# A change to a kernel

A Trainium2 kernel in raw Bass. Each change is traced through the code before it is run; then its result is given, and at the end why.

## The inputs

From the reference program:

~~~python
kernel_name = 'mk_vit_tower_d1_tok_img768_r4_859951'
~~~

The reference program's inputs, by name, type and shape:

~~~text
x: float32 [16, 3, 112, 112]
L0_tok_conv_w: float32 [192, 3, 16, 16]
L0_tok_conv_b: float32 [192]
L0_tok_pos_table: float32 [1024, 192]
L0_attn_W_Q: float32 [12, 192, 64]
L0_attn_b_Q: float32 [12, 64]
L0_attn_W_K: float32 [12, 192, 64]
L0_attn_b_K: float32 [12, 64]
L0_attn_W_V: float32 [12, 192, 64]
L0_attn_b_V: float32 [12, 64]
L0_attn_W_O: float32 [12, 64, 192]
L0_attn_b_O: float32 [192]
L0_ffn_gate_w: float32 [8, 192]
L0_ffn_w13: float32 [8, 1024, 192]
L0_ffn_w2: float32 [8, 192, 512]
L0_ffn_norm_w: float32 [8, 192]
~~~

## The kernel

This version passes the check below. Parts that the changes do not touch are left out, as marked.

~~~python
from contextlib import ExitStack
import numpy as np
import concourse.bass as bass
from concourse import mybir
IMAGES, CHANNELS, SIDE, PATCH = 16, 3, 112, 16
PER_SIDE = SIDE // PATCH
TOK = PER_SIDE * PER_SIDE
D = 192
DA, DR = 128, 64
HEADS, DH = 12, 64
QKV = HEADS * DH
HP = HEADS // 2
EXPERTS, TOPK, HID = 8, 2, 512
N = IMAGES * TOK
CAP = -(-5 * TOPK * N // (4 * EXPERTS))
GRID = 32
PT = 2 * TOK
PAIRS = IMAGES // 2
PH = 4
SLOT = 64
EVEN = TOK + 1
KC = CHANNELS * PATCH * PATCH // 128
STRIDE = 256
EROWS = (CAP + 1) // 2
EC = 2 * EROWS
JT = HID // 128
XW = D + 4
FAR = float(1 << 20)
LN_EPS, RMS_EPS = 1e-5, 1e-6
IGNORE = -100000.0
def vit_block(nc, patches, conv_w, w_qkv, w_o, w13, w2, by_column, by_row, before, blank, out):
    f32, f32r, bf16, u32 = mybir.dt.float32, mybir.dt.float32r, mybir.dt.bfloat16, mybir.dt.uint32
    ALU, ACT, AX = mybir.AluOpType, mybir.ActivationFunctionType, mybir.AxisListType
    slots = nc.dram_tensor("slots", [EXPERTS * STRIDE, XW], f32, kind="Internal").ap()
    with ExitStack() as ctx:
        def sb(name, shape, dt=f32):
            return ctx.enter_context(nc.sbuf_tensor(name, shape, dt))
        def sem(name):
            return ctx.enter_context(nc.semaphore(name))
# ... lines 40 to 45 left out
        bq, bk, bv = (columns[:, 128 + w * HP:128 + (w + 1) * HP] for w in range(3))
        gatew = columns[0:D // 2, 128 + 3 * HP:128 + 3 * HP + 2 * EXPERTS].rearrange("q (c e) -> q c e", c=2)
        mask = columns[:, 128 + 3 * HP + 2 * EXPERTS:]
        rowwise = sb("rowwise", [PT, 3 * D + TOPK * EXPERTS + PAIRS])
        posb, convb, bo = (rowwise[:, w * D:(w + 1) * D] for w in range(3))
        eno = rowwise[:, 3 * D:3 * D + TOPK * EXPERTS].rearrange("q (k e) -> q k e", k=TOPK)
        tno = rowwise[:, 3 * D + TOPK * EXPERTS:]
        earlier = sb("earlier", [PT, PT], bf16)
        ones = sb("ones", [PT, PT], bf16)
        mhalf = sb("mhalf", [PT, 1])
# ... lines 56 to 61 left out
        qT = sb("qT", [128, HP, PH, 2, SLOT])
        kB = sb("kB", [128, HP, PH, 2, 2, TOK])
# ... lines 64 to 87 left out
        row = sb("row", [PT, 2, TOPK, XW])
# ... lines 89 to 104 left out
        base = sb("base", [PT, 2, D])
        W13 = 2 * HID
        RAW = 2 * W13 + 2
        raw13 = [raw[:, j * RAW:(j + 1) * RAW] for j in range(2)]
        wo = raw[:, 0:HP * D].rearrange("q (c d) -> q c d", c=HP)
        wsp = wqkv[:].rearrange("q w s c n -> q (w s c n)")[:, 0:8 * W13].rearrange("q (j s c n) -> q j s c n", j=2, s=2, c=2)
        meta = sb("meta", [EROWS, EXPERTS, 2, 2])
        cwe = sb("cwe", [EROWS, 2, 2])
        toke = sb("toke", [EROWS, 2, 2], u32)
        zeA = sb("zeA", [128, 2, 2, EC], f32r)
        zeR = sb("zeR", [128, 2, EC], f32r)
        xflat = xp[:].rearrange("p a c t -> p (a c t)")
        w2s = xflat[:, 0:2 * JT * D].rearrange("p (j t d) -> p j t d", j=2, t=JT)
        xe = xflat[:, 2 * JT * D:2 * JT * D + 4 * XW].rearrange("p (j r d) -> p j r d", j=2, r=2)
        vflat = v[:].rearrange("p a n -> p (a n)")
        hT = vflat[:, 0:2 * JT * EC].rearrange("p (j t n) -> p j t n", j=2, t=JT)
        sg = vflat[:, 2 * JT * EC:2 * JT * EC + 4 * EC].rearrange("p (k n) -> p k n", k=4)
        ye = qT[:].rearrange("p a b c d -> p (a b c d)")[:, 0:4 * D].rearrange("p (j r d) -> p j r d", j=2, r=2)
        ps = ctx.enter_context(nc.psum_tensor("ps", [128, 8, 512], f32))
        ld_columns, ld_rowwise, ld_before, ld_wo, zeroed = (sem(x) for x in ("ld_columns", "ld_rowwise", "ld_before", "ld_wo", "zeroed"))
        ld_conv = [sem(f"ld_conv{j}") for j in range(2)]
        ld_x = [sem(f"ld_x{p}") for p in range(PH)]
        ld_qkv = [sem(f"ld_qkv{w}") for w in range(3)]
        ld_w = [sem(f"ld_w{j}") for j in range(2)]
        ld_d = [sem(f"ld_d{j}") for j in range(2)]
        ld_e = [sem(f"ld_e{j}") for j in range(2)]
# ... lines 131 to 140 left out
        y2T_ready, ssq_ready, rrms_ready, row_ready = (sem(x) for x in ("y2T_ready", "ssq_ready", "rrms_ready", "row_ready"))
# ... lines 142 to 145 left out
        based = [sem(f"based{a}") for a in range(2)]
        dve_seq, pool_seq = sem("dve_seq"), sem("pool_seq")
        et_done, gu_done, down_done = sem("et_done"), sem("gu_done"), sem("down_done")
        zehi_ready, zelo_ready, sg_ready, hT_ready = (sem(x) for x in ("zehi_ready", "zelo_ready", "sg_ready", "hT_ready"))
        ehi_ready, elo_ready, meta_ready, toke_ready, ye_ready = (sem(x) for x in ("ehi_ready", "elo_ready", "meta_ready", "toke_ready", "ye_ready"))
        added = [[sem(f"added{j}{r}") for r in range(2)] for j in range(2)]
        flushed = sem("flushed")
        held = sem("held")
        BIAS = 2
        counted = (et_done, gu_done, down_done, zehi_ready, zelo_ready, sg_ready, hT_ready, ehi_ready, elo_ready,
                   meta_ready, toke_ready, ye_ready, flushed)
        def at(per_expert, m, c, more=0):
            return 2 * per_expert * m + (BIAS + per_expert * c + more)
        CA = KC // 2
        FIRST, LAST = range(PH), range(PH, PAIRS)
        block = ctx.enter_context(nc.Block())
        def conv_bank(p):
            return PH + p if p < PH else 6
        def yt_bank(p):
            return p if p < PH else 7 if p < PAIRS - 2 else p % 2
        STEPS = range(-2, PAIRS + 2)
        def in_pairs(p):
            return 0 <= p < PAIRS
        def embedded(s):
            return (s + PH + 2,) if -2 <= s < 2 else ()
        @block.sync
        def _(sp):
            def load_w13(e, j):
                sp.dma_start(raw13[j], w13[e]).then_inc(ld_w[j], 16)
            def load_w2(e, j):
                sp.dma_start(w2s[:, j], w2[e]).then_inc(ld_d[j], 16)
            def load_slots(e, j):
                sp.dma_start(xe[:, j], slots[bass.ds(e * STRIDE, STRIDE), :].rearrange("(p two) d -> p two d", two=2)).then_inc(ld_e[j], 16)
            sp.dma_start(convw[:, 0:CA], conv_w[:, 0:CA]).then_inc(ld_conv[0], 16)
            sp.dma_start(xp[:, 0], patches[0]).then_inc(ld_x[0], 16)
            sp.dma_start(convw[:, CA:KC], conv_w[:, CA:KC]).then_inc(ld_conv[1], 16)
            for p in FIRST[1:]:
                sp.dma_start(xp[:, p], patches[p]).then_inc(ld_x[p], 16)
            for w in range(3):
                sp.dma_start(raw[:, w * 2 * QKV:(w + 1) * 2 * QKV], w_qkv[w]).then_inc(ld_qkv[w], 16)
            for c in counted:
                sp.sem_inc(c, BIAS)
            for p in FIRST:
                sp.wait_ge(conv_done, p + 1)
                sp.dma_start(xp[:, p], patches[PH + p]).then_inc(ld_x[p], 16)
            sp.wait_ge(wlo_ready, 1)
            sp.dma_start(wo, w_o).then_inc(ld_wo, 16)
            for e in range(EXPERTS):
                sp.dma_start(slots[e * STRIDE:(e + 1) * STRIDE, :], blank).then_inc(zeroed, 16)
            sp.dma_start(out[N:N + STRIDE, :], blank[:, 0:D]).then_inc(zeroed, 16)
            sp.wait_ge(wlo_ready, 3)
            sp.wait_ge(wo_ready, 1)
            sp.wait_ge(bo_done, 1)
            for j in range(2):
                load_w13(j, j)
            sp.wait_ge(conv_done, PAIRS)
            for j in range(2):
                load_w2(j, j)
            for p in range(PAIRS):
                sp.wait_ge(base_ready, p + 1)
                sp.dma_start(out[p * PT:(p + 1) * PT, :], base[:, p % 2, :]).then_inc(based[p % 2], 16)
            for a in range(2):
                for k in range(TOPK):
                    sp.wait_ge(scattered[a][k], 16 * PAIRS // 2)
            load_slots(0, 0)
            load_slots(1, 1)
            def reload(m, c, j):
                sp.wait_ge(elo_ready, at(1, m, c + 1))
                sp.wait_ge(zelo_ready, at(1, m, c + 1))
                load_w13(2 * m + c + 2, j)
                sp.wait_ge(et_done, at(1, m, c + 1))
                sp.wait_ge(meta_ready, at(1, m, c + 1))
                load_slots(2 * m + c + 2, j)
            def reload_w2(m, c, j):
                sp.wait_ge(down_done, at(2, m, c + 1))
                load_w2(2 * m + c + 2, j)
            reload(0, 0, 0)
            reload(0, 1, 1)
            with sp.Fori(0, EXPERTS // 2 - 2) as m:
                for j in range(2):
                    reload(m, 2 + j, j)
                    reload_w2(m, j, j)
            for j in range(2):
                reload_w2(EXPERTS // 2 - 2, j, j)
        @block.tensor
        def _(pe):
            mm = nc.tensor.matmul
# ... lines 233 to 286 left out
                    def tokens(t):
                        return t.rearrange("p a (i s) -> p (a i) s", i=2)[:, :, 0:EVEN]
# ... lines 289 to 361 left out
            def keep_busy(n, bank):
                for _ in range(n):
                    mm(ps[:, bank, :], filler[:, 0:128], filler[:], start=True, stop=True)
# ... lines 365 to 411 left out
            def transpose_x(e, j):
                for r in range(2):
                    c = r * EROWS
                    nc.tensor.transpose(ps[:, j, c:c + EROWS], xe[0:EROWS, j, r, 0:DA], ident[0:EROWS, 0:EROWS])
                    last = nc.tensor.transpose(ps[0:DR, j, EC + c:EC + c + EROWS], xe[0:EROWS, j, r, DA:D], ident[0:EROWS, 0:EROWS])
                last.then_inc(et_done, 1)
            def gate_up(m, c, j):
                pe.wait_ge(zehi_ready, at(1, m, c + 1))
                pe.wait_ge(elo_ready, at(1, m, c + 1))
                for jt in range(JT):
                    if c:
                        pe.wait_ge(hT_ready, at(JT, m, c, jt - 3))
                    for u in range(2):
                        o = ps[:, 2 + jt, u * EC:(u + 1) * EC]
                        w = slice(u * HID + 128 * jt, u * HID + 128 * (jt + 1))
                        mm(o, wsp[:, j, 0, 0, w], zeA[:, j, 0, :], start=True, stop=False)
                        mm(o, wsp[:, j, 1, 0, w], zeA[:, j, 0, :], start=False, stop=False)
                        if jt == 0 and u == 0:
                            pe.wait_ge(zelo_ready, at(1, m, c + 1))
                        mm(o, wsp[:, j, 0, 0, w], zeA[:, j, 1, :], start=False, stop=False)
                        mm(o, wsp[:, j, 0, 1, w], zeR[:, j, :], start=False, stop=False)
                        last = mm(o, wsp[:, j, 1, 1, w], zeR[:, j, :], start=False, stop=True)
                    last.then_inc(gu_done, 1)
            def down(m, c, j):
                pe.wait_ge(hT_ready, at(JT, m, c + 1))
                pe.wait_ge(ld_d[j], 16 * (m + 1))
                for r in range(2):
                    pe.wait_ge(ye_ready, at(2, m, c - 1, r + 1))
                    for jt in range(JT):
                        last = mm(ps[0:EROWS, 6 + r, 0:D], hT[:, j, jt, r * EROWS:(r + 1) * EROWS], w2s[:, j, jt, :],
                                  start=(jt == 0), stop=(jt == JT - 1))
                    last.then_inc(down_done, 1)
            for j in range(2):
                pe.wait_ge(ld_e[j], 16)
                transpose_x(j, j)
            keep_busy(4, 2)
            gate_up(0, 0, 0)
            with pe.Fori(0, EXPERTS // 2 - 1) as m:
                for j in range(2):
                    gate_up(m, 1 + j, 1 - j)
                    pe.wait_ge(ld_e[j], 16 * (m + 2))
                    pe.wait_ge(zelo_ready, at(1, m, 1 + j))
                    transpose_x(2 * m + 2 + j, j)
                    down(m, j, j)
            gate_up(EXPERTS // 2 - 1, 1, 1)
            for j in range(2):
                down(EXPERTS // 2 - 1, j, j)
        @block.scalar
        def _(act):
            A = nc.scalar.activation
            act.dma_start(columns[:], by_column).then_inc(ld_columns, 16)
            act.dma_start(rowwise[:], by_row).then_inc(ld_rowwise, 16)
            act.dma_start(earlier[:], before).then_inc(ld_before, 16)
            def y_hi(p):
                act.wait_ge(yt_done, p + 1)
                q, bank = p % PH, yt_bank(p)
                A(yA[:, 0, q, :].rearrange("q (i s) -> q i s", i=2)[:, :, 0:TOK], ps[:, bank, 0:PT].rearrange("q (i t) -> q i t", i=2), ACT.Copy)
                A(yR[0:DR, q, :].rearrange("q (i s) -> q i s", i=2)[:, :, 0:TOK], ps[0:DR, bank, 128:128 + PT].rearrange("q (i t) -> q i t", i=2),
                  ACT.Copy).then_inc(yhi_ready, 1)
            def queries_keys(half, some):
                for n in some:
                    w, hp = n // HP, n % HP
# ... lines 474 to 481 left out
            def split_qkv(w):
                act.wait_ge(ld_qkv[w], 16)
                A(wqkv[:, w, 0].rearrange("q c n -> q (c n)"), raw[:, 2 * QKV * w:2 * QKV * (w + 1)], ACT.Copy).then_inc(whi_ready, 1)
# ... lines 485 to 499 left out
            def exponentials(p):
                act.wait_ge(sx_ready, p + 1)
                if p >= 2:
                    act.wait_ge(pt_done, p - 1)
                A(prob[:, p % 2, :, 0:TOK], sm[:, p % 2], ACT.Exp).then_inc(exp_ready, 1)
            def values(p):
                act.wait_ge(v_done, p + 1)
                A(v[:, p % PH, :].rearrange("r (j n) -> r j n", j=2), ps[:, 2:4, 0:384], ACT.Copy).then_inc(v_ready, 1)
# ... lines 508 to 517 left out
            def rows(p):
                act.wait_ge(rrms_ready, p + 1)
                if p == 0:
                    act.wait_ge(ld_rowwise, 16)
                if p >= 2:
                    for k in range(TOPK):
                        act.wait_ge(scattered[p % 2][k], 16 * (p // 2))
                A(row[:, p % 2, :, 0:D], y2[:, p % PH, None, :].to_broadcast([PT, TOPK, D]), ACT.Copy, scale=rrms[:, p % 2:p % 2 + 1])
                A(row[:, p % 2, :, D + 1:D + 2], tno[:, p:p + 1, None].to_broadcast([PT, TOPK, 1]), ACT.Copy).then_inc(row_ready, 1)
            def transposed_y2(p):
                act.wait_ge(y2t_done, p + 1)
                if p >= 1:
                    act.wait_ge(lg_done, p)
                A(y2T[:], ps[0:D // 2, 7, 0:2 * PT].rearrange("q (c t) -> q c t", c=2), ACT.Copy).then_inc(y2T_ready, 1)
            split_qkv(0)
            act.wait_ge(y_zeroed, 1)
# ... lines 534 to 545 left out
            for s in STEPS:
# ... lines 547 to 568 left out
                if s == PH - 2:
                    queries_keys(1, range(2 * HP))
                    exponentials(s + 2)
            def split_hi(j, c):
                A(wsp[:, j, 0, c, :], raw13[j][:, c * W13:(c + 1) * W13], ACT.Copy).then_inc(ehi_ready, 1)
            def x_hi(m, c, j):
                act.wait_ge(et_done, at(1, m, c + 1))
                A(zeA[:, j, 0, :], ps[:, j, 0:EC], ACT.Copy, scale=raw13[j][:, 2 * W13:2 * W13 + 1])
                A(zeR[0:DR, j, :], ps[0:DR, j, EC:2 * EC], ACT.Copy, scale=raw13[j][0:DR, 2 * W13 + 1:2 * W13 + 2]).then_inc(zehi_ready, 1)
            def silu(m, c, jt):
                act.wait_ge(gu_done, at(JT, m, c, jt + 1))
                if c:
                    act.wait_ge(hT_ready, at(JT, m, c, jt - 3))
                A(sg[:, jt, :], ps[:, 2 + jt, 0:EC], ACT.Silu).then_inc(sg_ready, 1)
            def weigh(m, c, j):
                act.wait_ge(toke_ready, at(1, m, c + 1))
                act.wait_ge(flushed, at(1, m, c - 1))
                for r in range(2):
                    act.wait_ge(down_done, at(2, m, c, r + 1))
                    A(ye[0:EROWS, j, r, :], ps[0:EROWS, 6 + r, 0:D], ACT.Copy, scale=cwe[:, j, r:r + 1]).then_inc(ye_ready, 1)
            for j in range(2):
                act.wait_ge(ld_w[j], 16)
                for c in range(2):
                    split_hi(j, c)
            for j in range(2):
                x_hi(0, j, j)
            for jt in range(JT):
                silu(0, 0, jt)
            with act.Fori(0, EXPERTS // 2 - 1) as m:
                for j in range(2):
                    for jt in range(JT):
                        silu(m, 1 + j, jt)
                        if jt == 0:
                            act.wait_ge(ld_w[j], 16 * (m + 2))
                        if jt < 2:
                            split_hi(j, jt)
                    x_hi(m, 2 + j, j)
                    weigh(m, j, j)
            for jt in range(JT):
                silu(EXPERTS // 2 - 1, 1, jt)
            for j in range(2):
                weigh(EXPERTS // 2 - 1, j, j)
        @block.gpsimd
        def _(pool):
            P = nc.gpsimd
# ... lines 614 to 630 left out
            def norm(p):
                a = slice(p % 2, p % 2 + 1)
                pool.wait_ge(mv_ready, p + 1)
                power(rstd[:, a], ve[:, a], mv[:, p % 2, 1:2], 1.0, LN_EPS).then_inc(rstd_ready, 1)
            def biased(p):
                pool.wait_ge(y_ready, p + 1)
                pool.wait_ge(bo_ready, 1)
                P.tensor_tensor(h[:, p, :], h[:, p, :], bo[:], ALU.add).then_inc(hb_ready, 1)
            def shift(p):
                pool.wait_ge(smax_ready, p + 1)
                P.tensor_tensor(sm[:, p % 2], sm[:, p % 2], smax[:, p % 2, :, None].to_broadcast([128, HEADS, TOK]), ALU.subtract).then_inc(sx_ready, 1)
            def scatter(p):
                pool.wait_ge(row_ready, p + 1)
                pool.wait_ge(slot_ready, p + 1)
                if p == 0:
                    pool.wait_ge(zeroed, 16 * (EXPERTS + 1))
                for k in range(TOPK):
                    P.indirect_dma_start(slots, bass.IndirectOffsetOnAxis(slot[:, p % PH, k:k + 1], 0), row[:, p % 2, k, :], None,
                                         bounds_check=EXPERTS * STRIDE - 1, oob_is_err=False).then_inc(scattered[p % 2][k], 16)
            for p in FIRST:
                norm(p)
            for s in STEPS:
# ... lines 653 to 658 left out
                if in_pairs(s - 1):
                    a = slice((s - 1) % 2, (s - 1) % 2 + 1)
                    pool.wait_ge(mv2_ready, s)
                    power(rstd2[:, a], ve2[:, a], mv2[:, (s - 1) % 2, 1:2], 1.0, LN_EPS).then_inc(rstd2_ready, 1)
                    pool.wait_ge(ssq_ready, s)
                    power(rrms[:, a], msq[:, a], ssq[:, a], 1.0 / D, RMS_EPS / 4).then_inc(rrms_ready, 1)
                if in_pairs(s - 2):
                    pool.wait_ge(before_done, s - 1)
                    P.tensor_tensor(seen[:], seen[:], both[:, s % 2, :], ALU.add).then_inc(seen_ready, 1)
                    scatter(s - 2)
                if s == PH - 2:
                    shift(s + 2)
            for a in range(2):
                pool.wait_ge(based[a], 16 * PAIRS // 2)
            pool.wait_ge(zeroed, 16 * (EXPERTS + 1))
            with pool.Fori(0, EXPERTS // 2) as m:
                for j in range(2):
                    for r in range(2):
                        pool.wait_ge(ye_ready, at(2, m, j, r + 1))
                        pool.sem_inc(held, 1)
                        P.indirect_dma_start(out, bass.IndirectOffsetOnAxis(toke[:, j, r:r + 1], 0), ye[0:EROWS, j, r, :], None,
                                             bounds_check=N + STRIDE - 1, oob_is_err=True, compute_op=ALU.add).then_inc(added[j][r], 16)
                    for r in range(2):
                        pool.wait_ge(added[j][r], 16 * (m + 1))
                    pool.sem_inc(flushed, 1)
        @block.vector
        def _(dve):
            V = nc.vector
            n = 0
            def mark(ins):
                nonlocal n
                n += 1
                ins.then_inc(dve_seq, 1)
                return n
            def then(ins):
                dve.wait_ge(dve_seq, mark(ins))
            def embed(p):
# ... lines 696 to 708 left out
                def two(t):
                    return t.rearrange("q (i s) -> q i s", i=2)
# ... lines 711 to 713 left out
            def keys(half, some):
                for hp in some:
                    m = HP + hp
                    dve.wait_ge(qk_done, 2 * HP * half + m + 1)
                    o = ps[DH:128, (0, 1, 4, 5)[m % 4], 0:2 * PH * EVEN].rearrange("q (s t) -> q s t", t=EVEN)
                    V.tensor_scalar(kB[DH:128, hp].rearrange("q p i a t -> q (p i) a t")[:, :, 1, :], o[:, :, 0:TOK], bk[DH:128, hp:hp + 1], None,
                                    ALU.add).then_inc(k1_ready, 1)
            def soften(p):
                a = p % 2
                dve.wait_ge(s_done, p + 1)
                if p >= 2:
                    dve.wait_ge(exp_ready, p - 1)
                for b in range(2):
                    last = V.scalar_tensor_tensor(sm[:, a, 6 * b:6 * b + 6, :], ps[:, b, 0:3 * PT].rearrange("q (h t) -> q h t", t=TOK), DH ** -0.5,
                                                  mask[:, None, :].to_broadcast([128, 6, TOK]), ALU.mult, ALU.add)
                last.then_inc(sm_ready, 1)
                dve.wait_ge(sm_ready, p + 1)
                V.reduce_max(smax[:, a, :], sm[:, a], AX.X).then_inc(smax_ready, 1)
# ... lines 732 to 737 left out
            def outputs_lo(p):
                dve.wait_ge(zhi_ready, p + 1)
                V.tensor_tensor(zs[:, p % 2, 1].rearrange("q (b h) t -> q b (h t)", b=2), ps[:, 4:6, 0:3 * PT],
                                zs[:, p % 2, 0].rearrange("q (b h) t -> q b (h t)", b=2).bitcast(f32), ALU.subtract).then_inc(z_ready, 1)
            def norm2(p):
                dve.wait_ge(rstd2_ready, p + 1)
                V.tensor_scalar(y2[:, p % PH, :], h2[:, p % PH, :], mv2[:, p % 2, 0:1], rstd2[:, p % 2:p % 2 + 1], ALU.subtract, ALU.mult).then_inc(y2_ready, 1)
# ... lines 745 to 866 left out
                if s == PH - 2:
                    keys(1, range(HP))
                    soften(s + 2)
            def split_lo(m, c, j, half):
                dve.wait_ge(ehi_ready, at(2, m, c, half + 1))
                last = V.tensor_tensor(wsp[:, j, 1, half, :], raw13[j][:, half * W13:(half + 1) * W13], wsp[:, j, 0, half, :].bitcast(f32), ALU.subtract)
                if half:
                    last.then_inc(elo_ready, 1)
            def x_lo(m, c, j):
                dve.wait_ge(ld_e[j], 16 * (m + 1 + c // 2))
                dve.sem_inc(held, 1)
                V.tensor_copy(meta[:, 2 * m + c, :, :], xe[0:EROWS, j, :, D:D + 2]).then_inc(meta_ready, 1)
                dve.wait_ge(zehi_ready, at(1, m, c + 1))
                V.scalar_tensor_tensor(zeA[:, j, 1, :], ps[:, j, 0:EC], raw13[j][:, 2 * W13:2 * W13 + 1], zeA[:, j, 0, :].bitcast(f32), ALU.mult, ALU.subtract)
                V.scalar_tensor_tensor(zeR[DR:128, j, :], ps[0:DR, j, EC:2 * EC], raw13[j][0:DR, 2 * W13 + 1:2 * W13 + 2], zeR[0:DR, j, :].bitcast(f32),
                                       ALU.mult, ALU.subtract).then_inc(zelo_ready, 1)
            def gated(m, c, j, jt):
                dve.wait_ge(sg_ready, at(JT, m, c, jt + 1))
                V.tensor_tensor(hT[:, j, jt, :], sg[:, jt, :], ps[:, 2 + jt, EC:2 * EC], ALU.mult).then_inc(hT_ready, 1)
            def numbers(m, c, j):
                dve.wait_ge(ye_ready, at(2, m, c - 1))
                dve.wait_ge(flushed, at(1, m, c - 1))
                dve.sem_inc(held, 1)
                V.tensor_copy(cwe[:, j, :], meta[:, 2 * m + c, :, 0])
                V.tensor_copy(toke[:, j, :], meta[:, 2 * m + c, :, 1]).then_inc(toke_ready, 1)
            for j in range(2):
                for half in range(2):
                    split_lo(0, j, j, half)
            for j in range(2):
                x_lo(0, j, j)
            for jt in range(JT):
                gated(0, 0, 0, jt)
            with dve.Fori(0, EXPERTS // 2 - 1) as m:
                for j in range(2):
                    for jt in range(JT):
                        gated(m, 1 + j, 1 - j, jt)
                        if jt < 2:
                            split_lo(m, 2 + j, j, jt)
                    numbers(m, j, j)
                    x_lo(m, 2 + j, j)
            for jt in range(JT):
                gated(EXPERTS // 2 - 1, 1, 1, jt)
            for j in range(2):
                numbers(EXPERTS // 2 - 1, j, j)
def kernel(x, L0_tok_conv_w, L0_tok_conv_b, L0_tok_pos_table, L0_attn_W_Q, L0_attn_b_Q, L0_attn_W_K, L0_attn_b_K,
           L0_attn_W_V, L0_attn_b_V, L0_attn_W_O, L0_attn_b_O, L0_ffn_gate_w, L0_ffn_w13, L0_ffn_w2, L0_ffn_norm_w):
    import concourse.bacc as bacc
    from concourse.bass_utils import run_bass_kernel_spmd
    A = np.asarray
    px = A(x).reshape(PAIRS, 2, CHANNELS, PER_SIDE, PATCH, PER_SIDE, PATCH).transpose(0, 2, 4, 6, 1, 3, 5)
    px = px.reshape(PAIRS, KC, 128, PT).transpose(0, 2, 1, 3)
    cell = np.arange(PER_SIDE) * GRID // PER_SIDE
    ids = (cell[:, None] * GRID + cell).reshape(-1)
    pos = A(L0_tok_pos_table)[np.concatenate([ids, ids])]
    def rows(a):
        return np.broadcast_to(A(a).reshape(1, -1), (PT, A(a).size))
    def parts(w):
        return np.concatenate([w[:DA], np.concatenate([w[DA:], w[DA:]])], axis=1)
    def qkv(w):
        return parts(A(w).transpose(1, 0, 2).reshape(D, QKV))
    def head_bias(b):
        return A(b).reshape(HP, 128).T
    w13 = [np.concatenate([parts(A(L0_ffn_w13)[e].T), parts(A(L0_ffn_norm_w)[e][:, None])], axis=1) for e in range(EXPERTS)]
    blank = np.zeros((STRIDE, XW), np.float32)
    blank[:, D + 1] = N + np.arange(STRIDE)
    causal = np.zeros((128, TOK), np.float32)
    tri = np.where(np.arange(TOK)[:, None] >= np.arange(TOK), 0.0, IGNORE)
    causal[0:TOK], causal[SLOT:SLOT + TOK] = tri, tri
    gate = np.zeros((128, 2 * EXPERTS), np.float32)
    gate[0:D // 2] = A(L0_ffn_gate_w).T.reshape(2, D // 2, EXPERTS).transpose(1, 0, 2).reshape(D // 2, 2 * EXPERTS)
    arrays = {
        "patches": px,
        "conv_w": A(L0_tok_conv_w).reshape(D, KC, 128).transpose(2, 1, 0),
        "w_qkv": np.stack([qkv(L0_attn_W_Q), qkv(L0_attn_W_K), qkv(L0_attn_W_V)]),
        "w_o": A(L0_attn_W_O).reshape(HP, 128, D).transpose(1, 0, 2),
        "w13": np.stack(w13),
        "w2": A(L0_ffn_w2).transpose(0, 2, 1).reshape(EXPERTS, JT, 128, D).transpose(0, 2, 1, 3),
        "by_column": np.concatenate([np.eye(128, dtype=np.float32), head_bias(L0_attn_b_Q), head_bias(L0_attn_b_K), head_bias(L0_attn_b_V), gate, causal], axis=1),
        "by_row": np.concatenate([pos, rows(L0_tok_conv_b), rows(L0_attn_b_O), rows(np.tile(np.arange(EXPERTS, dtype=np.float32), TOPK)),
                                  np.arange(N, dtype=np.float32).reshape(PAIRS, PT).T], axis=1),
        "before": np.triu(np.ones((PT, PT), np.float32), 1).astype(mybir.dt.np(mybir.dt.bfloat16)),
        "blank": blank,
    }
    nc = bacc.Bacc("TRN2", target_bir_lowering=False, num_devices=1)
    feed, args = {}, []
    for name, a in arrays.items():
        feed[name] = np.ascontiguousarray(a)
        args.append(nc.dram_tensor(name, feed[name].shape, mybir.dt.from_np(feed[name].dtype), kind="ExternalInput").ap())
    out = nc.dram_tensor("out", (N + STRIDE, D), mybir.dt.float32, kind="ExternalOutput").ap()
    vit_block(nc, *args, out)
    got = run_bass_kernel_spmd(nc, [feed], core_ids=[0])
    return got.results[0]["out"][:N].reshape(IMAGES, TOK, D)
~~~

## The check

Each version is built for the chip and then run in the instruction-level simulator with its race detector on. The run must end, and the outputs must be finite and agree with the reference within bounds. A version can fail by a data race, a semaphore race, a deadlock, NaN or inf, wrong values, a read of memory that it has not written, or a refusal by the build. The simulator fills memory that was never written with NaN and refuses most reads of bytes that still belong to an earlier tile.

## Change 1, to the kernel above

~~~diff
--- before.py
+++ after.py
@@ -25,13 +25,18 @@
 EC = 2 * EROWS
 JT = HID // 128
 XW = D + 4
+LAID = 112
+PER = N // LAID
+HALVES = ((0, 4 * D), (4 * D, PER * D))
 FAR = float(1 << 20)
 LN_EPS, RMS_EPS = 1e-5, 1e-6
 IGNORE = -100000.0
-def vit_block(nc, patches, conv_w, w_qkv, w_o, w13, w2, by_column, by_row, before, blank, out):
+def vit_block(nc, patches, conv_w, w_qkv, w_o, w13, w2, by_column, by_row, before, blank, zeros, out):
     f32, f32r, bf16, u32 = mybir.dt.float32, mybir.dt.float32r, mybir.dt.bfloat16, mybir.dt.uint32
     ALU, ACT, AX = mybir.AluOpType, mybir.ActivationFunctionType, mybir.AxisListType
     slots = nc.dram_tensor("slots", [EXPERTS * STRIDE, XW], f32, kind="Internal").ap()
+    parts = nc.dram_tensor("parts", [TOPK * N + EXPERTS * STRIDE, D], f32, kind="Internal").ap()
+    bases = nc.dram_tensor("bases", [N, D], f32, kind="Internal").ap()
     with ExitStack() as ctx:
         def sb(name, shape, dt=f32):
             return ctx.enter_context(nc.sbuf_tensor(name, shape, dt))
@@ -46,10 +51,10 @@
         bq, bk, bv = (columns[:, 128 + w * HP:128 + (w + 1) * HP] for w in range(3))
         gatew = columns[0:D // 2, 128 + 3 * HP:128 + 3 * HP + 2 * EXPERTS].rearrange("q (c e) -> q c e", c=2)
         mask = columns[:, 128 + 3 * HP + 2 * EXPERTS:]
-        rowwise = sb("rowwise", [PT, 3 * D + TOPK * EXPERTS + PAIRS])
+        rowwise = sb("rowwise", [PT, 3 * D + TOPK * EXPERTS + TOPK * PAIRS])
         posb, convb, bo = (rowwise[:, w * D:(w + 1) * D] for w in range(3))
         eno = rowwise[:, 3 * D:3 * D + TOPK * EXPERTS].rearrange("q (k e) -> q k e", k=TOPK)
-        tno = rowwise[:, 3 * D + TOPK * EXPERTS:]
+        tno = rowwise[:, 3 * D + TOPK * EXPERTS:].rearrange("q (p k) -> q p k", k=TOPK)
         earlier = sb("earlier", [PT, PT], bf16)
         ones = sb("ones", [PT, PT], bf16)
         mhalf = sb("mhalf", [PT, 1])
@@ -108,9 +113,8 @@
         raw13 = [raw[:, j * RAW:(j + 1) * RAW] for j in range(2)]
         wo = raw[:, 0:HP * D].rearrange("q (c d) -> q c d", c=HP)
         wsp = wqkv[:].rearrange("q w s c n -> q (w s c n)")[:, 0:8 * W13].rearrange("q (j s c n) -> q j s c n", j=2, s=2, c=2)
-        meta = sb("meta", [EROWS, EXPERTS, 2, 2])
-        cwe = sb("cwe", [EROWS, 2, 2])
-        toke = sb("toke", [EROWS, 2, 2], u32)
+        cwe = sb("cwe", [EROWS, EXPERTS, 2])
+        toke = sb("toke", [EROWS, EXPERTS, 2], u32)
         zeA = sb("zeA", [128, 2, 2, EC], f32r)
         zeR = sb("zeR", [128, 2, EC], f32r)
         xflat = xp[:].rearrange("p a c t -> p (a c t)")
@@ -119,7 +123,11 @@
         vflat = v[:].rearrange("p a n -> p (a n)")
         hT = vflat[:, 0:2 * JT * EC].rearrange("p (j t n) -> p j t n", j=2, t=JT)
         sg = vflat[:, 2 * JT * EC:2 * JT * EC + 4 * EC].rearrange("p (k n) -> p k n", k=4)
-        ye = qT[:].rearrange("p a b c d -> p (a b c d)")[:, 0:4 * D].rearrange("p (j r d) -> p j r d", j=2, r=2)
+        qflat = qT[:].rearrange("p a b c d -> p (a b c d)")
+        ye = qflat[:, 0:4 * D].rearrange("p (j r d) -> p j r d", j=2, r=2)
+        kflat = kB[:].rearrange("q h p i a t -> q (h p i a t)")
+        acc = kflat[0:LAID, 0:PER * D]
+        part = kflat[0:LAID, PER * D:3 * PER * D].rearrange("q (k n) -> q k n", k=TOPK)
         ps = ctx.enter_context(nc.psum_tensor("ps", [128, 8, 512], f32))
         ld_columns, ld_rowwise, ld_before, ld_wo, zeroed = (sem(x) for x in ("ld_columns", "ld_rowwise", "ld_before", "ld_wo", "zeroed"))
         ld_conv = [sem(f"ld_conv{j}") for j in range(2)]
@@ -147,15 +155,11 @@
         dve_seq, pool_seq = sem("dve_seq"), sem("pool_seq")
         et_done, gu_done, down_done = sem("et_done"), sem("gu_done"), sem("down_done")
         zehi_ready, zelo_ready, sg_ready, hT_ready = (sem(x) for x in ("zehi_ready", "zelo_ready", "sg_ready", "hT_ready"))
-        ehi_ready, elo_ready, meta_ready, toke_ready, ye_ready = (sem(x) for x in ("ehi_ready", "elo_ready", "meta_ready", "toke_ready", "ye_ready"))
-        added = [[sem(f"added{j}{r}") for r in range(2)] for j in range(2)]
-        flushed = sem("flushed")
-        held = sem("held")
-        BIAS = 2
-        counted = (et_done, gu_done, down_done, zehi_ready, zelo_ready, sg_ready, hT_ready, ehi_ready, elo_ready,
-                   meta_ready, toke_ready, ye_ready, flushed)
-        def at(per_expert, m, c, more=0):
-            return 2 * per_expert * m + (BIAS + per_expert * c + more)
+        ehi_ready, elo_ready, toke_ready, ye_ready = (sem(x) for x in ("ehi_ready", "elo_ready", "toke_ready", "ye_ready"))
+        sent = [[sem(f"sent{j}{r}") for r in range(2)] for j in range(2)]
+        ld_base = sem("ld_base")
+        ld_part = [[sem(f"ld_part{k}{b}") for b in range(2)] for k in range(TOPK)]
+        summed_ready, stored = sem("summed_ready"), sem("stored")
         CA = KC // 2
         FIRST, LAST = range(PH), range(PH, PAIRS)
         block = ctx.enter_context(nc.Block())
@@ -183,16 +187,14 @@
                 sp.dma_start(xp[:, p], patches[p]).then_inc(ld_x[p], 16)
             for w in range(3):
                 sp.dma_start(raw[:, w * 2 * QKV:(w + 1) * 2 * QKV], w_qkv[w]).then_inc(ld_qkv[w], 16)
-            for c in counted:
-                sp.sem_inc(c, BIAS)
             for p in FIRST:
                 sp.wait_ge(conv_done, p + 1)
                 sp.dma_start(xp[:, p], patches[PH + p]).then_inc(ld_x[p], 16)
             sp.wait_ge(wlo_ready, 1)
             sp.dma_start(wo, w_o).then_inc(ld_wo, 16)
             for e in range(EXPERTS):
-                sp.dma_start(slots[e * STRIDE:(e + 1) * STRIDE, :], blank).then_inc(zeroed, 16)
-            sp.dma_start(out[N:N + STRIDE, :], blank[:, 0:D]).then_inc(zeroed, 16)
+                sp.dma_start(slots[e * STRIDE:(e + 1) * STRIDE, :], blank[e * STRIDE:(e + 1) * STRIDE, :]).then_inc(zeroed, 16)
+            sp.dma_start(parts[0:TOPK * N, :].rearrange("(q n) d -> q (n d)", q=LAID), zeros).then_inc(zeroed, 16)
             sp.wait_ge(wlo_ready, 3)
             sp.wait_ge(wo_ready, 1)
             sp.wait_ge(bo_done, 1)
@@ -203,30 +205,37 @@
                 load_w2(j, j)
             for p in range(PAIRS):
                 sp.wait_ge(base_ready, p + 1)
-                sp.dma_start(out[p * PT:(p + 1) * PT, :], base[:, p % 2, :]).then_inc(based[p % 2], 16)
+                sp.dma_start(bases[p * PT:(p + 1) * PT, :], base[:, p % 2, :]).then_inc(based[p % 2], 16)
             for a in range(2):
                 for k in range(TOPK):
                     sp.wait_ge(scattered[a][k], 16 * PAIRS // 2)
             load_slots(0, 0)
             load_slots(1, 1)
-            def reload(m, c, j):
-                sp.wait_ge(elo_ready, at(1, m, c + 1))
-                sp.wait_ge(zelo_ready, at(1, m, c + 1))
-                load_w13(2 * m + c + 2, j)
-                sp.wait_ge(et_done, at(1, m, c + 1))
-                sp.wait_ge(meta_ready, at(1, m, c + 1))
-                load_slots(2 * m + c + 2, j)
-            def reload_w2(m, c, j):
-                sp.wait_ge(down_done, at(2, m, c + 1))
-                load_w2(2 * m + c + 2, j)
-            reload(0, 0, 0)
-            reload(0, 1, 1)
-            with sp.Fori(0, EXPERTS // 2 - 2) as m:
-                for j in range(2):
-                    reload(m, 2 + j, j)
-                    reload_w2(m, j, j)
+            for a in range(2):
+                sp.wait_ge(based[a], 16 * PAIRS // 2)
+            sp.dma_start(acc, bases.rearrange("(q n) d -> q (n d)", q=LAID)).then_inc(ld_base, 16)
+            for e in range(EXPERTS - 2):
+                j = e % 2
+                sp.wait_ge(elo_ready, e + 1)
+                sp.wait_ge(zelo_ready, e + 1)
+                load_w13(e + 2, j)
+                sp.wait_ge(et_done, e + 1)
+                sp.wait_ge(toke_ready, e + 1)
+                load_slots(e + 2, j)
+                if e >= 1:
+                    sp.wait_ge(down_done, 2 * e)
+                    load_w2(e + 1, 1 - j)
+            sp.wait_ge(down_done, 2 * (EXPERTS - 2))
+            load_w2(EXPERTS - 1, 1)
             for j in range(2):
-                reload_w2(EXPERTS // 2 - 2, j, j)
+                for r in range(2):
+                    sp.wait_ge(sent[j][r], 16 * EXPERTS // 2)
+            for b, (lo, hi) in enumerate(HALVES):
+                sp.dma_start(part[:, 0, lo:hi], parts[0:N, :].rearrange("(q n) d -> q (n d)", q=LAID)[:, lo:hi]).then_inc(ld_part[0][b], 16)
+            for b, (lo, hi) in enumerate(HALVES):
+                sp.wait_ge(summed_ready, b + 1)
+                sp.dma_start(out.rearrange("(q n) d -> q (n d)", q=LAID)[:, lo:hi], acc[:, lo:hi]).then_inc(stored, 16)
+            sp.wait_ge(stored, 32)
         @block.tensor
         def _(pe):
             mm = nc.tensor.matmul
@@ -415,47 +424,48 @@
                     nc.tensor.transpose(ps[:, j, c:c + EROWS], xe[0:EROWS, j, r, 0:DA], ident[0:EROWS, 0:EROWS])
                     last = nc.tensor.transpose(ps[0:DR, j, EC + c:EC + c + EROWS], xe[0:EROWS, j, r, DA:D], ident[0:EROWS, 0:EROWS])
                 last.then_inc(et_done, 1)
-            def gate_up(m, c, j):
-                pe.wait_ge(zehi_ready, at(1, m, c + 1))
-                pe.wait_ge(elo_ready, at(1, m, c + 1))
+            def gate_up(e):
+                j = e % 2
+                pe.wait_ge(zehi_ready, e + 1)
+                pe.wait_ge(elo_ready, e + 1)
                 for jt in range(JT):
-                    if c:
-                        pe.wait_ge(hT_ready, at(JT, m, c, jt - 3))
+                    if e >= 1:
+                        pe.wait_ge(hT_ready, JT * (e - 1) + jt + 1)
                     for u in range(2):
                         o = ps[:, 2 + jt, u * EC:(u + 1) * EC]
                         w = slice(u * HID + 128 * jt, u * HID + 128 * (jt + 1))
                         mm(o, wsp[:, j, 0, 0, w], zeA[:, j, 0, :], start=True, stop=False)
                         mm(o, wsp[:, j, 1, 0, w], zeA[:, j, 0, :], start=False, stop=False)
                         if jt == 0 and u == 0:
-                            pe.wait_ge(zelo_ready, at(1, m, c + 1))
+                            pe.wait_ge(zelo_ready, e + 1)
                         mm(o, wsp[:, j, 0, 0, w], zeA[:, j, 1, :], start=False, stop=False)
                         mm(o, wsp[:, j, 0, 1, w], zeR[:, j, :], start=False, stop=False)
                         last = mm(o, wsp[:, j, 1, 1, w], zeR[:, j, :], start=False, stop=True)
                     last.then_inc(gu_done, 1)
-            def down(m, c, j):
-                pe.wait_ge(hT_ready, at(JT, m, c + 1))
-                pe.wait_ge(ld_d[j], 16 * (m + 1))
+            def down(e):
+                j = e % 2
+                pe.wait_ge(hT_ready, JT * (e + 1))
+                pe.wait_ge(ld_d[j], 16 * (e // 2 + 1))
                 for r in range(2):
-                    pe.wait_ge(ye_ready, at(2, m, c - 1, r + 1))
+                    if e >= 1:
+                        pe.wait_ge(ye_ready, 2 * (e - 1) + r + 1)
                     for jt in range(JT):
                         last = mm(ps[0:EROWS, 6 + r, 0:D], hT[:, j, jt, r * EROWS:(r + 1) * EROWS], w2s[:, j, jt, :],
                                   start=(jt == 0), stop=(jt == JT - 1))
                     last.then_inc(down_done, 1)
-            for j in range(2):
-                pe.wait_ge(ld_e[j], 16)
-                transpose_x(j, j)
+            for e in range(2):
+                pe.wait_ge(ld_e[e], 16)
+                transpose_x(e, e)
             keep_busy(4, 2)
-            gate_up(0, 0, 0)
-            with pe.Fori(0, EXPERTS // 2 - 1) as m:
-                for j in range(2):
-                    gate_up(m, 1 + j, 1 - j)
-                    pe.wait_ge(ld_e[j], 16 * (m + 2))
-                    pe.wait_ge(zelo_ready, at(1, m, 1 + j))
-                    transpose_x(2 * m + 2 + j, j)
-                    down(m, j, j)
-            gate_up(EXPERTS // 2 - 1, 1, 1)
-            for j in range(2):
-                down(EXPERTS // 2 - 1, j, j)
+            gate_up(0)
+            for e in range(EXPERTS):
+                if e + 1 < EXPERTS:
+                    gate_up(e + 1)
+                if e + 2 < EXPERTS:
+                    pe.wait_ge(ld_e[e % 2], 16 * (e // 2 + 2))
+                    pe.wait_ge(zelo_ready, e + 1)
+                    transpose_x(e + 2, e % 2)
+                down(e)
         @block.scalar
         def _(act):
             A = nc.scalar.activation
@@ -523,7 +533,7 @@
                     for k in range(TOPK):
                         act.wait_ge(scattered[p % 2][k], 16 * (p // 2))
                 A(row[:, p % 2, :, 0:D], y2[:, p % PH, None, :].to_broadcast([PT, TOPK, D]), ACT.Copy, scale=rrms[:, p % 2:p % 2 + 1])
-                A(row[:, p % 2, :, D + 1:D + 2], tno[:, p:p + 1, None].to_broadcast([PT, TOPK, 1]), ACT.Copy).then_inc(row_ready, 1)
+                A(row[:, p % 2, :, D + 1:D + 2], tno[:, p, :, None], ACT.Copy).then_inc(row_ready, 1)
             def transposed_y2(p):
                 act.wait_ge(y2t_done, p + 1)
                 if p >= 1:
@@ -571,43 +581,48 @@
                     exponentials(s + 2)
             def split_hi(j, c):
                 A(wsp[:, j, 0, c, :], raw13[j][:, c * W13:(c + 1) * W13], ACT.Copy).then_inc(ehi_ready, 1)
-            def x_hi(m, c, j):
-                act.wait_ge(et_done, at(1, m, c + 1))
+            def x_hi(e):
+                j = e % 2
+                act.wait_ge(et_done, e + 1)
                 A(zeA[:, j, 0, :], ps[:, j, 0:EC], ACT.Copy, scale=raw13[j][:, 2 * W13:2 * W13 + 1])
                 A(zeR[0:DR, j, :], ps[0:DR, j, EC:2 * EC], ACT.Copy, scale=raw13[j][0:DR, 2 * W13 + 1:2 * W13 + 2]).then_inc(zehi_ready, 1)
-            def silu(m, c, jt):
-                act.wait_ge(gu_done, at(JT, m, c, jt + 1))
-                if c:
-                    act.wait_ge(hT_ready, at(JT, m, c, jt - 3))
+            def silu(e, jt):
+                act.wait_ge(gu_done, JT * e + jt + 1)
+                if e >= 1:
+                    act.wait_ge(hT_ready, JT * (e - 1) + jt + 1)
                 A(sg[:, jt, :], ps[:, 2 + jt, 0:EC], ACT.Silu).then_inc(sg_ready, 1)
-            def weigh(m, c, j):
-                act.wait_ge(toke_ready, at(1, m, c + 1))
-                act.wait_ge(flushed, at(1, m, c - 1))
+            def weigh(e):
+                j = e % 2
+                act.wait_ge(toke_ready, e + 1)
                 for r in range(2):
-                    act.wait_ge(down_done, at(2, m, c, r + 1))
-                    A(ye[0:EROWS, j, r, :], ps[0:EROWS, 6 + r, 0:D], ACT.Copy, scale=cwe[:, j, r:r + 1]).then_inc(ye_ready, 1)
+                    if e >= 2:
+                        act.wait_ge(sent[j][r], 16 * (e // 2))
+                    act.wait_ge(down_done, 2 * e + r + 1)
+                    A(ye[0:EROWS, j, r, :], ps[0:EROWS, 6 + r, 0:D], ACT.Copy, scale=cwe[:, e, r:r + 1]).then_inc(ye_ready, 1)
             for j in range(2):
                 act.wait_ge(ld_w[j], 16)
                 for c in range(2):
                     split_hi(j, c)
+            for e in range(2):
+                x_hi(e)
+            for jt in range(JT):
+                silu(0, jt)
+            for e in range(EXPERTS):
+                if e + 1 < EXPERTS:
+                    for jt in range(JT):
+                        silu(e + 1, jt)
+                        if e + 2 < EXPERTS and jt < 2:
+                            if jt == 0:
+                                act.wait_ge(ld_w[e % 2], 16 * (e // 2 + 2))
+                            split_hi(e % 2, jt)
+                if e + 2 < EXPERTS:
+                    x_hi(e + 2)
+                weigh(e)
             for j in range(2):
-                x_hi(0, j, j)
-            for jt in range(JT):
-                silu(0, 0, jt)
-            with act.Fori(0, EXPERTS // 2 - 1) as m:
-                for j in range(2):
-                    for jt in range(JT):
-                        silu(m, 1 + j, jt)
-                        if jt == 0:
-                            act.wait_ge(ld_w[j], 16 * (m + 2))
-                        if jt < 2:
-                            split_hi(j, jt)
-                    x_hi(m, 2 + j, j)
-                    weigh(m, j, j)
-            for jt in range(JT):
-                silu(EXPERTS // 2 - 1, 1, jt)
-            for j in range(2):
-                weigh(EXPERTS // 2 - 1, j, j)
+                for r in range(2):
+                    act.wait_ge(sent[j][r], 16 * EXPERTS // 2)
+            for b, (lo, hi) in enumerate(HALVES):
+                act.dma_start(part[:, 1, lo:hi], parts[N:2 * N, :].rearrange("(q n) d -> q (n d)", q=LAID)[:, lo:hi]).then_inc(ld_part[1][b], 16)
         @block.gpsimd
         def _(pool):
             P = nc.gpsimd
@@ -668,19 +683,12 @@
                     scatter(s - 2)
                 if s == PH - 2:
                     shift(s + 2)
-            for a in range(2):
-                pool.wait_ge(based[a], 16 * PAIRS // 2)
-            pool.wait_ge(zeroed, 16 * (EXPERTS + 1))
-            with pool.Fori(0, EXPERTS // 2) as m:
-                for j in range(2):
-                    for r in range(2):
-                        pool.wait_ge(ye_ready, at(2, m, j, r + 1))
-                        pool.sem_inc(held, 1)
-                        P.indirect_dma_start(out, bass.IndirectOffsetOnAxis(toke[:, j, r:r + 1], 0), ye[0:EROWS, j, r, :], None,
-                                             bounds_check=N + STRIDE - 1, oob_is_err=True, compute_op=ALU.add).then_inc(added[j][r], 16)
-                    for r in range(2):
-                        pool.wait_ge(added[j][r], 16 * (m + 1))
-                    pool.sem_inc(flushed, 1)
+            for e in range(EXPERTS):
+                for r in range(2):
+                    pool.wait_ge(toke_ready, e + 1)
+                    pool.wait_ge(ye_ready, 2 * e + r + 1)
+                    P.indirect_dma_start(parts, bass.IndirectOffsetOnAxis(toke[:, e, r:r + 1], 0), ye[0:EROWS, e % 2, r, :], None,
+                                         bounds_check=TOPK * N + EXPERTS * STRIDE - 1, oob_is_err=True).then_inc(sent[e % 2][r], 16)
         @block.vector
         def _(dve):
             V = nc.vector
@@ -867,47 +875,44 @@
                 if s == PH - 2:
                     keys(1, range(HP))
                     soften(s + 2)
-            def split_lo(m, c, j, half):
-                dve.wait_ge(ehi_ready, at(2, m, c, half + 1))
+            def split_lo(e, half):
+                j = e % 2
+                dve.wait_ge(ehi_ready, 2 * e + half + 1)
                 last = V.tensor_tensor(wsp[:, j, 1, half, :], raw13[j][:, half * W13:(half + 1) * W13], wsp[:, j, 0, half, :].bitcast(f32), ALU.subtract)
                 if half:
                     last.then_inc(elo_ready, 1)
-            def x_lo(m, c, j):
-                dve.wait_ge(ld_e[j], 16 * (m + 1 + c // 2))
-                dve.sem_inc(held, 1)
-                V.tensor_copy(meta[:, 2 * m + c, :, :], xe[0:EROWS, j, :, D:D + 2]).then_inc(meta_ready, 1)
-                dve.wait_ge(zehi_ready, at(1, m, c + 1))
+            def x_lo(e):
+                j = e % 2
+                dve.wait_ge(ld_e[j], 16 * (e // 2 + 1))
+                V.tensor_copy(cwe[:, e, :], xe[0:EROWS, j, :, D])
+                V.tensor_copy(toke[:, e, :], xe[0:EROWS, j, :, D + 1]).then_inc(toke_ready, 1)
+                dve.wait_ge(zehi_ready, e + 1)
                 V.scalar_tensor_tensor(zeA[:, j, 1, :], ps[:, j, 0:EC], raw13[j][:, 2 * W13:2 * W13 + 1], zeA[:, j, 0, :].bitcast(f32), ALU.mult, ALU.subtract)
                 V.scalar_tensor_tensor(zeR[DR:128, j, :], ps[0:DR, j, EC:2 * EC], raw13[j][0:DR, 2 * W13 + 1:2 * W13 + 2], zeR[0:DR, j, :].bitcast(f32),
                                        ALU.mult, ALU.subtract).then_inc(zelo_ready, 1)
-            def gated(m, c, j, jt):
-                dve.wait_ge(sg_ready, at(JT, m, c, jt + 1))
-                V.tensor_tensor(hT[:, j, jt, :], sg[:, jt, :], ps[:, 2 + jt, EC:2 * EC], ALU.mult).then_inc(hT_ready, 1)
-            def numbers(m, c, j):
-                dve.wait_ge(ye_ready, at(2, m, c - 1))
-                dve.wait_ge(flushed, at(1, m, c - 1))
-                dve.sem_inc(held, 1)
-                V.tensor_copy(cwe[:, j, :], meta[:, 2 * m + c, :, 0])
-                V.tensor_copy(toke[:, j, :], meta[:, 2 * m + c, :, 1]).then_inc(toke_ready, 1)
-            for j in range(2):
+            def gated(e, jt):
+                dve.wait_ge(sg_ready, JT * e + jt + 1)
+                V.tensor_tensor(hT[:, e % 2, jt, :], sg[:, jt, :], ps[:, 2 + jt, EC:2 * EC], ALU.mult).then_inc(hT_ready, 1)
+            for e in range(2):
                 for half in range(2):
-                    split_lo(0, j, j, half)
-            for j in range(2):
-                x_lo(0, j, j)
+                    split_lo(e, half)
+            for e in range(2):
+                x_lo(e)
             for jt in range(JT):
-                gated(0, 0, 0, jt)
-            with dve.Fori(0, EXPERTS // 2 - 1) as m:
-                for j in range(2):
-                    for jt in range(JT):
-                        gated(m, 1 + j, 1 - j, jt)
-                        if jt < 2:
-                            split_lo(m, 2 + j, j, jt)
-                    numbers(m, j, j)
-                    x_lo(m, 2 + j, j)
-            for jt in range(JT):
-                gated(EXPERTS // 2 - 1, 1, 1, jt)
-            for j in range(2):
-                numbers(EXPERTS // 2 - 1, j, j)
+                gated(0, jt)
+            for e in range(EXPERTS - 1):
+                for jt in range(JT):
+                    gated(e + 1, jt)
+                    if e + 2 < EXPERTS and jt < 2:
+                        split_lo(e + 2, jt)
+                if e + 2 < EXPERTS:
+                    x_lo(e + 2)
+            dve.wait_ge(ld_base, 16)
+            for b, (lo, hi) in enumerate(HALVES):
+                dve.wait_ge(ld_part[0][b], 16)
+                then(V.tensor_tensor(acc[:, lo:hi], acc[:, lo:hi], part[:, 0, lo:hi], ALU.add))
+                dve.wait_ge(ld_part[1][b], 16)
+                V.tensor_tensor(acc[:, lo:hi], acc[:, lo:hi], part[:, 1, lo:hi], ALU.add).then_inc(summed_ready, 1)
 def kernel(x, L0_tok_conv_w, L0_tok_conv_b, L0_tok_pos_table, L0_attn_W_Q, L0_attn_b_Q, L0_attn_W_K, L0_attn_b_K,
            L0_attn_W_V, L0_attn_b_V, L0_attn_W_O, L0_attn_b_O, L0_ffn_gate_w, L0_ffn_w13, L0_ffn_w2, L0_ffn_norm_w):
     import concourse.bacc as bacc
@@ -927,8 +932,8 @@
     def head_bias(b):
         return A(b).reshape(HP, 128).T
     w13 = [np.concatenate([parts(A(L0_ffn_w13)[e].T), parts(A(L0_ffn_norm_w)[e][:, None])], axis=1) for e in range(EXPERTS)]
-    blank = np.zeros((STRIDE, XW), np.float32)
-    blank[:, D + 1] = N + np.arange(STRIDE)
+    blank = np.zeros((EXPERTS * STRIDE, XW), np.float32)
+    blank[:, D + 1] = TOPK * N + np.arange(EXPERTS * STRIDE)
     causal = np.zeros((128, TOK), np.float32)
     tri = np.where(np.arange(TOK)[:, None] >= np.arange(TOK), 0.0, IGNORE)
     causal[0:TOK], causal[SLOT:SLOT + TOK] = tri, tri
@@ -943,16 +948,17 @@
         "w2": A(L0_ffn_w2).transpose(0, 2, 1).reshape(EXPERTS, JT, 128, D).transpose(0, 2, 1, 3),
         "by_column": np.concatenate([np.eye(128, dtype=np.float32), head_bias(L0_attn_b_Q), head_bias(L0_attn_b_K), head_bias(L0_attn_b_V), gate, causal], axis=1),
         "by_row": np.concatenate([pos, rows(L0_tok_conv_b), rows(L0_attn_b_O), rows(np.tile(np.arange(EXPERTS, dtype=np.float32), TOPK)),
-                                  np.arange(N, dtype=np.float32).reshape(PAIRS, PT).T], axis=1),
+                                  np.arange(TOPK * N, dtype=np.float32).reshape(TOPK, PAIRS, PT).transpose(2, 1, 0).reshape(PT, PAIRS * TOPK)], axis=1),
         "before": np.triu(np.ones((PT, PT), np.float32), 1).astype(mybir.dt.np(mybir.dt.bfloat16)),
         "blank": blank,
+        "zeros": np.zeros((LAID, TOPK * N * D // LAID), np.float32),
     }
     nc = bacc.Bacc("TRN2", target_bir_lowering=False, num_devices=1)
     feed, args = {}, []
     for name, a in arrays.items():
         feed[name] = np.ascontiguousarray(a)
         args.append(nc.dram_tensor(name, feed[name].shape, mybir.dt.from_np(feed[name].dtype), kind="ExternalInput").ap())
-    out = nc.dram_tensor("out", (N + STRIDE, D), mybir.dt.float32, kind="ExternalOutput").ap()
+    out = nc.dram_tensor("out", (N, D), mybir.dt.float32, kind="ExternalOutput").ap()
     vit_block(nc, *args, out)
     got = run_bass_kernel_spmd(nc, [feed], core_ids=[0])
-    return got.results[0]["out"][:N].reshape(IMAGES, TOK, D)
+    return got.results[0]["out"].reshape(IMAGES, TOK, D)
~~~

### Trace

1. Hunks in order.
 - Constants: N = 16·49 = 784, LAID = 112, PER = 7, HALVES = (0,768),(768,1344). A `zeros` argument and DRAM tensors `parts` [1568+2048, 192] and `bases` [784, 192] are added.
 - `rowwise`/`tno`: 16 token columns instead of 8, viewed (p k).
 - `meta` goes; `cwe` and `toke` get one column pair per expert.
 - `acc` and `part` are views of `kB`.
 - Semaphores: `added`, `flushed`, `held`, `meta_ready` and BIAS go; `sent`, `ld_base`, `ld_part`, `summed_ready`, `stored` come.
 - SP: blanks per expert, zeros into `parts`, base rows into `bases`, unrolled reloads, final loads and stores.
 - PE, ACT, Pool and DVE: loops unrolled over e; Pool scatters plainly into `parts`; DVE sums at the end.
 - Host: `blank` [2048, 196], new by_row, `zeros`, `out` (784, 192).

2. Shapes. `kB` has 6·4·2·2·49 = 4704 fp32 per partition; `acc` plus `part` take 3·1344 = 4032. `parts[0:1568]` with q=112 gives 14·192 = 2688 columns, equal to `TOPK * N * D // LAID`. `bases`, each half of `parts` and `out` give 7·192 = 1344. The argument order follows the dictionary: blank, zeros, then `out`. SBUF changes by −128 (`meta`) +48 +48 +32 = 0 bytes per partition.

3. Are the row numbers right? `arange(1568).reshape(2,8,98).transpose(2,1,0)` puts k·784 + p·98 + q at column 2p+k, and `tno[:, p, :, None]` is [98,2,1], matching `row[:, p % 2, :, D + 1:D + 2]`. `blank` numbers unused slots 1568..3615, and the bound is 3615. CAP = ⌈7840/32⌉ = 245, EROWS = 123, so 246 slots per expert are sent; every index is distinct. Numbers this small are exact in fp32.

4. Does a dropped token leave NaN in `parts`? Rows 0..1567 are zeroed by the ninth `zeroed` DMA. Pool removed a wait on `zeroed`, but `scatter(0)` still waits `16 * (EXPERTS + 1)` = 144 = 8+1 DMAs, before any expert scatter on that engine. Every row read is therefore zero or overwritten after the zeros landed.

5. Unordered Pool DMAs: r=0 and r=1, and successive experts, may be in flight together. The Trainium skill's DMA page says nothing orders two DMAs without a completion semaphore, and warns about accumulation on shared bytes and repeated destinations. Here the accumulate is gone and step 3 makes destinations disjoint, so no order is required.

6. `ye` reuse. Act's `weigh(2)` waits `sent[0][r]` ≥ 16, the DMA of expert 0; `weigh(6)` waits 48, three DMAs; expert 7 waits `sent[1][r]` ≥ 48. A DMA for e is issued only after `ye_ready` ≥ 2e+r+1, itself after that wait, so one DMA per semaphore is in flight. The total is 4·16 = 64, the value SP and Act wait for at the end. Partial counts cannot satisfy a wait early.

7. `cwe`/`toke`. `x_lo(e)` waits `ld_e[j]` ≥ 16(e//2+1), copies column D to `cwe[:, e]` and D+1 to `toke[:, e]`, incrementing only on the second. Is the first covered? The skill's VectorE page describes in-order issue, with a warning that a same-engine read-after-write needs a semaphore; here no later DVE instruction reads `cwe`. The reader is Act after the second copy's completion, and the PSUM page calls the VectorE queue strict FIFO. Columns are per expert, so dropping the waits of `numbers` loses no reuse guard. `load_slots(e+2)` waits `et_done` ≥ e+1 and `toke_ready` ≥ e+1, both readers of `xe[j]`.

8. Weights. `load_w13(e+2)` waits `elo_ready` and `zelo_ready` ≥ e+1; Act's reads precede through `ehi` and `zehi`. `split_hi` for expert 2 comes after `silu(1,0)`, whose `gu_done` ≥ 5 proves `gate_up(0)` finished, and after `ld_w[0]` ≥ 32. `split_lo(2,half)` waits `ehi_ready` ≥ 5, 6. For w2: e=1 waits `down_done` ≥ 2 and loads expert 2 into half 0; e=5 waits 10 and loads 6; the tail waits 12 and loads 7 into half 1. `down(e)` waits 16(e//2+1): 16, 32, 64 for e = 0, 2, 6.

9. PSUM. `transpose_x(e+2)` into bank e%2 waits `zelo_ready` ≥ e+1, after both readers. `gate_up(e)` into banks 2..5 waits `hT_ready` ≥ 4(e−1)+jt+1, after `silu` and `gated`. `down(e)` into bank 6+r waits `ye_ready` ≥ 2(e−1)+r+1. The e=0 waits left out were met at once before: `at(2, 0, -1, 1)` is 1, below the bias of 2. The two `u` groups of a bank run one after the other. `hT[(e+1)%2]` is rewritten after `gu_done` of `gate_up(e+1)`, later on PE than `down(e-1)`. `sg[jt]` is guarded by `hT_ready`.

10. Deadlock? First trips: SP e=0 needs `elo` 1, `zelo` 1, `et` 1, `toke` 1, all from prologues. PE runs `gate_up(1)`, takes slots 2, transposes, `down(0)`. SP e=1 loads slots 3 before blocking on `down_done` ≥ 2, which PE reaches. DVE `x_lo(2)` needs `zehi` 3, from Act after `et_done` 3; PE needs no later DVE work before that transpose, only `gated(0,jt)`. Act then does `weigh(0)`, releasing `down(1)`. Middle e=3: `gate_up(4)` needs `elo` 5, `zehi` 5, made in Act/DVE trip e=2. Last: PE e=6 runs `gate_up(7)` and `down(6)`; e=7 only `down(7)`; Act runs `weigh(7)`. DVE's loop ends with `gated(7,·)`. No cycle appears.

11. `acc` over `kB`: can PE still read keys? SP first waits `base_ready` to 8, `scattered` to 64 each and `based` to 64. The routed rows come from pairs' attention outputs, so scores of all pairs precede by dataflow. The lines of `scores` and of base's writer are left out, and so are possible other views of `kB`. The `part` loads come later still, after all `sent`. `bases` is fully landed by the same `based` waits.

12. Final sum. DVE waits `ld_base` ≥ 16 and `ld_part[0][b]`; `then` waits the first add's `dve_seq` before the second reads `acc`, closing the same-engine read-after-write. `ld_part[1][b]` has its own semaphore. SP stores a half after `summed_ready` ≥ b+1, and `stored` ≥ 32 is the full count of two DMAs. All DVE operands start at partition 0. The result is base plus both expert contributions, as before.

13. Are removed names still used? Every printed use of `at`, `meta`, `added`, `flushed` and `held` is rewritten. Removing the `held` increments leaves adjacent waits before an instruction, a form `scatter` already uses. Net semaphores rise by four.

14. No fault has been followed to a failure. The riskiest new access is the DMA of `bases` into `acc` over `kB`; `sp.wait_ge(based[a], 16 * PAIRS // 2)` and the `scattered` waits close it. Next is the plain scatter, closed by distinct row numbers and the `sent` totals. The forecast is that the version passes.

Verdict before the run: it passes the check (chance of passing: 87 in 100).

### Result

The version passed the check. It also gave the right result on a Trainium2 chip.

## Why change 1 passed

A near version failed with a data race:

~~~text
RaceCondition: Single-core race (core 0)
WRITE(parts) without proper synchronization with prior op WRITE(parts) that updates sent00 to 16, but this WRITE only waited on sent00 >= 0. Both are SDMA packets (numbered per (queue, engine) ring, over the whole run, in the order their producers registered them): prior is packet #16 on SWDGE queue 0 (qPoolDynamic) engine 1; current is packet #18 on SWDGE queue 0 (qPoolDynamic) engine 7: different SDMA engines of one queue, and nothing but a waited semaphore orders packets across engines. Remedy: wait the earlier DMA's semaphore before issuing the later one, or keep every packet of one destin [cut]
[cut]
~~~

From that version to this one:

~~~diff
--- before.py
+++ after.py
@@ -36,5 +36,5 @@
     ALU, ACT, AX = mybir.AluOpType, mybir.ActivationFunctionType, mybir.AxisListType
     slots = nc.dram_tensor("slots", [EXPERTS * STRIDE, XW], f32, kind="Internal").ap()
-    parts = nc.dram_tensor("parts", [TOPK * N + STRIDE, D], f32, kind="Internal").ap()
+    parts = nc.dram_tensor("parts", [TOPK * N + EXPERTS * STRIDE, D], f32, kind="Internal").ap()
     bases = nc.dram_tensor("bases", [N, D], f32, kind="Internal").ap()
     with ExitStack() as ctx:
@@ -194,5 +194,5 @@
             sp.dma_start(wo, w_o).then_inc(ld_wo, 16)
             for e in range(EXPERTS):
-                sp.dma_start(slots[e * STRIDE:(e + 1) * STRIDE, :], blank).then_inc(zeroed, 16)
+                sp.dma_start(slots[e * STRIDE:(e + 1) * STRIDE, :], blank[e * STRIDE:(e + 1) * STRIDE, :]).then_inc(zeroed, 16)
             sp.dma_start(parts[0:TOPK * N, :].rearrange("(q n) d -> q (n d)", q=LAID), zeros).then_inc(zeroed, 16)
             sp.wait_ge(wlo_ready, 3)
@@ -689,5 +689,5 @@
                     pool.wait_ge(ye_ready, 2 * e + r + 1)
                     P.indirect_dma_start(parts, bass.IndirectOffsetOnAxis(toke[:, e, r:r + 1], 0), ye[0:EROWS, e % 2, r, :], None,
-                                         bounds_check=TOPK * N + STRIDE - 1, oob_is_err=True).then_inc(sent[e % 2][r], 16)
+                                         bounds_check=TOPK * N + EXPERTS * STRIDE - 1, oob_is_err=True).then_inc(sent[e % 2][r], 16)
         @block.vector
         def _(dve):
@@ -933,6 +933,6 @@
         return A(b).reshape(HP, 128).T
     w13 = [np.concatenate([parts(A(L0_ffn_w13)[e].T), parts(A(L0_ffn_norm_w)[e][:, None])], axis=1) for e in range(EXPERTS)]
-    blank = np.zeros((STRIDE, XW), np.float32)
-    blank[:, D + 1] = TOPK * N + np.arange(STRIDE)
+    blank = np.zeros((EXPERTS * STRIDE, XW), np.float32)
+    blank[:, D + 1] = TOPK * N + np.arange(EXPERTS * STRIDE)
     causal = np.zeros((128, TOK), np.float32)
     tri = np.where(np.arange(TOK)[:, None] >= np.arange(TOK), 0.0, IGNORE)
~~~

The easiest place to break was the unordered scatters into `parts`. Pool issues `P.indirect_dma_start(parts, ...)` for each `e` and `r` after waiting only `toke_ready` and `ye_ready`, so scatters of different experts can be in flight together. The DMA page of the Trainium skill says that nothing orders DMAs across the 16 engines except a waited completion semaphore. Safety therefore rests on disjoint destination rows.

Routed tokens have distinct numbers 0 to 1567. Unused slots get theirs from `blank[:, D + 1] = TOPK * N + np.arange(EXPERTS * STRIDE)`, sliced per expert by `blank[e * STRIDE:(e + 1) * STRIDE, :]`. That gives 1568 to 3615, 256 private spare rows per expert, and `parts` and `bounds_check` are sized to match.

The near version used one `blank` of 256 rows for every expert. Slot i of any two experts, if unused in both, then named the same row 1568 + i. Its message reports two writes of `parts`, the prior one raising `sent00` to 16 (expert 0, `r` 0), the current one having waited only on `sent00 >= 0`. The current DMA's expert is not named. By the code it is expert 1, on a shared spare row: expert 0's `r` 1 names other rows, and scatters from expert 2 on follow `weigh(2)`, which waits `sent[0][0]` for 16. The spare rows are never read by the final sum, so the race would not alter `out` (not run).

The trace in hindsight. The forecast was right. Steps 3 and 5 decided it: unused slots are numbered 1568..3615, every index is distinct, and the plain scatters therefore need no order. The near version's message confirms that this distinctness carries the case.

Step 6's "The total is 4·16 = 64, the value SP and Act wait for at the end" holds, since 16·8/2 is 64. Its "after that wait, so one DMA per semaphore is in flight" also holds, since `weigh(e)` waits `sent[j][r]` first. 

Step 11 rested on left-out lines (`scores`, the writer of base, other views of `kB`); the pass settles that doubt for the simulator's run. The chip run gave the right result.

To carry over. When accumulating, ordered scatters become plain, unordered ones, check that every destination row, including the dummy rows of unused slots, is distinct across all scatters that can be in flight together.
